# Six-layer windowed-attention transformer with gated feed-forward, software-pipelined over batch entries

A Trainium2 kernel in raw Bass, and a series of changes to it. Each change is traced through the code, then its result is given.

A step is one batch entry of one layer, 24 steps in all. Every engine but `sp` runs the same `iteration(s)` with its own stage functions: the back part of step s (output projection, norm, first feed-forward product), the attention of s+1, the projection of s+2 and the finish (second feed-forward product) of s-1, interleaved over 16 slots. The tensor engine writes four pairs of PSUM banks (`PF`, `PA`, `PO`, `PB`); `act` and `dve` read them, pool forms products in SBUF, and `sp` loads the next layer's weights. The order comes from semaphores that are never lowered: `at(per_step, s, k)` is the count after event k of step s, so every stage must raise exactly the assumed number per step.

## The inputs

The reference program's inputs, by name, type and shape:

~~~text
x: float32 [4, 256, 128]
ctx_768: float32 [4, 256, 96]
L0_attn_Wq: float32 [128, 128]
L0_attn_bq: float32 [128]
L0_attn_Wk: float32 [128, 128]
L0_attn_bk: float32 [128]
L0_attn_Wv: float32 [128, 128]
L0_attn_bv: float32 [128]
L0_attn_Wo: float32 [128, 128]
L0_attn_bo: float32 [128]
L0_xattn_Wq: float32 [128, 128]
L0_xattn_bq: float32 [128]
L0_xattn_Wk: float32 [96, 128]
L0_xattn_bk: float32 [128]
L0_xattn_Wv: float32 [96, 128]
L0_xattn_bv: float32 [128]
L0_ffn_Wqkv: float32 [6, 128, 3072]
L0_ffn_q_scale: float32 [6, 64]
L0_ffn_k_scale: float32 [6, 64]
L0_ffn_Wo: float32 [6, 1024, 128]
L0_ffn_ln_g: float32 [6, 128]
L0_ffn_ln_b: float32 [6, 128]
L0_ffn_W1: float32 [6, 128, 682]
L0_ffn_b1: float32 [6, 682]
L0_ffn_W2: float32 [6, 341, 128]
L0_ffn_b2: float32 [6, 128]
~~~

## The kernel

This version passes the check below. Parts that the changes do not touch are left out, as marked.

~~~python
import numpy as np
import concourse.bass as bass
from concourse import mybir
from contextlib import ExitStack
F32 = mybir.dt.float32
BF16 = mybir.dt.bfloat16
ALU = mybir.AluOpType
ACT = mybir.ActivationFunctionType
AX = mybir.AxisListType
P = 128
B, N, D = 4, 256, 128
T = B * N
DC = 96
DEPTH, HEADS, DH, WIN = 6, 16, 64, 32
INNER = HEADS * DH
QKV = 3 * INNER
FF = int(D * 4 * 2 / 3)
FCH = [128, 128, FF - 256]
NT = N // P
CH = 512
HC = CH // DH
SPAN = P + WIN
STW = SPAN + P
GROUPS = [(0, 3), (3, 6), (6, 9), (9, 12), (12, 14), (14, 16)]
NG = len(GROUPS)
VW = DH + 1
NCOL = 8
EPS = 1e-5
RSQRT_STEPS = 12
RSQRT_MAGIC = float(0x5F3759DF)
BIG = -1.0e30
def build(nc, a, out):
    ctx = ExitStack()
    with ctx:
        ctx.enter_context(nc.allow_low_precision(reason="shift of the softmax is rounded to bf16, and used alike in numerator and sum"))
        def sb(name, shape, dt=F32):
            return ctx.enter_context(nc.sbuf_tensor(name, shape, dt))
        def sem(name):
            return ctx.enter_context(nc.semaphore(name))
# ... lines 40 to 91 left out
        ps = [ctx.enter_context(nc.psum_tensor(f"ps{i}", [P, 512], F32)) for i in range(8)]
        PF = ps[0:2]
        PA = ps[2:4]
        PO = ps[4:6]
        PB = ps[6:8]
# ... lines 97 to 106 left out
        s_raw = sem("raw_ready")
        s_sq = sem("squares_ready")
        s_ssq = sem("ssq_ready")
        s_clamp = sem("ssq_clamped")
        s_rn = sem("rnorm_steps")
        s_rmul = sem("rope_products_ready")
        s_radd = sem("rope_sum_ready")
        s_rope = sem("rope_ready")
        s_v = sem("v_ready")
        s_qkt = sem("qk_t_ready")
        s_negm = sem("negm_ready")
        s_negt = sem("negm_t_ready")
        s_probs = sem("probs_ready")
        s_av = sem("values_weighted")
        s_rsum = sem("rsum_ready")
        s_o = sem("o_ready")
        s_oth = sem("o_t_high_ready")
        s_ot = sem("o_t_ready")
        s_wh = {n: sem(f"{n}_high_ready") for n in ("wqkv", "wo", "w1", "w2")}
# ... lines 126 to 149 left out
        def at(per_step, s, k):
            if type(s) is tuple:
                layer, b = s
                return layer * (B * per_step) + (b * per_step + k + 1)
            return s * per_step + k + 1
        def plus(s, n):
            if type(s) is tuple:
                layer, b = s
                return (layer + (b + n) // B, (b + n) % B) if (b + n) // B else (layer, b + n)
            return s + n
        def batch(s):
            return s[1] if type(s) is tuple else s % B
        def first(s):
            return type(s) is not tuple and s == 0
        def last_step(s):
            return type(s) is not tuple and s == DEPTH * B - 1
        F_USES, A_USES, B_USES = 10, (11, 10), (6, 5)
        OT = [(1, 0), (0, 0), (1, 1), (0, 1)]
        WO_, MEAN, VAR, RSTD, G01, C2, A01 = (0, 2), (1, 2), (0, 3), (1, 3), (0, 4), (1, 4), (0, 5)
        def chunk_of(slot):
            return (slot // 4, slot % 4) if slot < 8 else ((slot - 8) // 2, 4 + slot % 2)
        ROPE_SLOTS = (4, 5, 7, 8, 10, 11, 13, 14)
        FIRST_TURN = 9
        def chunk_use(slot):
            return slot // 2 if slot < 10 else 6
        def turn_use(n):
            return 5 if n < 2 else 6 + n // 2
        def last_layer(s):
            return type(s) is not tuple and s >= (DEPTH - 1) * B
        def has_next(s):
            return type(s) is tuple or layer_of(s) + 1 < DEPTH
        def layer_of(s):
            return s[0] if type(s) is tuple else s // B
        def rsqrt_guess(dve, dst, src, minus_half, done, count):
            tsc = nc.vector.tensor_scalar
            bits = lambda ap: ap.bitcast(mybir.dt.int32)
            tsc(bits(dst), bits(src), 1, None, ALU.logical_shift_right).then_inc(done, 1)
            tsc(minus_half, src, -0.5, None, ALU.mult).then_inc(done, 1)
            dve.wait_ge(done, count(0))
            tsc(bits(dst), bits(dst), -1.0, RSQRT_MAGIC, ALU.mult, ALU.add).then_inc(done, 1)
        def rsqrt(dve, dst, src, scratch, done, count):
            tt = nc.vector.tensor_tensor
            minus_half, tmp = scratch
            rsqrt_guess(dve, dst, src, minus_half, done, count)
            for n in range(3):
                dve.wait_ge(done, count(3 * n + 2))
                tt(tmp, dst, dst, ALU.mult).then_inc(done, 1)
                dve.wait_ge(done, count(3 * n + 3))
                tt(tmp, tmp, minus_half, ALU.mult).then_inc(done, 1)
                dve.wait_ge(done, count(3 * n + 4))
                nc.vector.scalar_tensor_tensor(out=dst, in0=tmp, scalar=1.5, in1=dst, op0=ALU.add,
                                               op1=ALU.mult).then_inc(done, 1)
# ... lines 202 to 212 left out
        WQ, WK, WV, WOT, XQ, XK, XV, SAME = range(8)
# ... lines 214 to 221 left out
        E_PE = ["q0", "q1", "k0", "k1", "v0", "v1", "s0", "s1", "att0", "att1", "wo0", "wo1", "mean0", "mean1",
                "var0", "var1", "xk0", "xk1", "xv0", "xv1", "xq0", "xq1", "sc0", "sc1", "sc2", "sc3", "tr0", "tr1", "tr2",
                "tr3", "xo0", "xo1", "xo2", "xo3", "mean2", "mean3", "var2", "var3"]
        E_ACT = ["exp0", "exp1", "exp2", "exp3", "att0", "att1", "sq0", "sq1", "soft0", "soft1", "soft2", "soft3",
                 "tr0", "tr1", "tr2", "tr3", "sq2", "sq3"]
        E_DVE = ["neg0", "neg1", "neg2", "neg3", "pos0", "pos1", "pos2", "pos3", "v0", "v1", "q0", "q1", "k0", "k1",
# ... lines 228 to 230 left out
        F_PE = ["mean0", "mean1", "var0", "var1"]
        F_ACT = ["sq0", "sq1"]
        F_DVE = ["sum0", "sum1", "yc0", "yc1", "var0", "var1", "y0", "y1"]
        N_ENTRY_LOADS = 25
# ... lines 235 to 244 left out
        E_LOADS, C_LOADS = 15 * 16, 5 * 16
# ... lines 246 to 275 left out
            def norm_sums(src, ready, sq_ready, b0, b1):
                for g in range(2):
                    ready(g)
                    done(mm(ps[b0 + g][:, :], mean_w[:, :], half(src, g), start=True, stop=True))
                for g in range(2):
                    sq_ready(g)
                    done(mm(ps[b1 + g][:, :], mean_w[:, :], half(ysq, g), start=True, stop=True))
# ... lines 283 to 376 left out
            def norm(k, b0, b1):
                for g in range(2):
                    pe_did(f"mean{k + g}")
                    if g == 0:
                        dve_did(f"y{k + 1}")
                    done(tt(half(yc, g), half(y, g), ps[b0 + g][:, :], ALU.subtract))
                for g in range(2):
                    pe_did(f"var{k + g}")
                    done(tsc(half(yvar, g), ps[b1 + g][:, :], EPS, None, ALU.add))
            def entry_rsqrt(k):
                dve_did(f"var{k + 1}")
                start = RSQRT_STEPS * (k // 2)
                rsqrt(dve, yrstd, yvar, (y, ysq), e_rstd, lambda i: start + i + 1)
                dve.wait_ge(e_rstd, start + RSQRT_STEPS)
# ... lines 391 to 431 left out
        def entry_gpsimd(pool):
            nc.gpsimd.memset(warm[:, :], 0.0).then_inc(s_zero, 1)
            nc.gpsimd.memset(gate[:, 2, :], 0.0).then_inc(s_zero, 1)
            nc.gpsimd.memset(value[:, 2, :], 0.0).then_inc(s_zero, 1)
            nc.gpsimd.memset(v[:, :, :, :].rearrange("p a t (h e) -> p (a t h) e", e=VW)[:, :, DH:VW], 1.0).then_inc(s_zero, 1)
        def final_tensor(pe):
            dve_did = lambda name: pe.wait_ge(f_dve, F_DVE.index(name) + 1)
            for g in range(2):
                dve_did(f"sum{g}")
                nc.tensor.matmul(ps[g][:, :], mean_w[:, :], half(y, g), start=True, stop=True).then_inc(f_pe, 1)
            for g in range(2):
                pe.wait_ge(f_act, g + 1)
                nc.tensor.matmul(ps[2 + g][:, :], mean_w[:, :], half(ysq, g), start=True, stop=True).then_inc(f_pe, 1)
        def final_scalar(act):
            for g in range(2):
                act.wait_ge(f_dve, F_DVE.index(f"yc{g}") + 1)
                nc.scalar.activation(half(ysq, g), half(yc, g), ACT.Square).then_inc(f_act, 1)
        def final_vector(dve):
# ... lines 450 to 465 left out
        def final_store(eng):
            for g in range(2):
                eng.wait_ge(f_dve, F_DVE.index(f"y{g}") + 1)
                eng.dma_start(out[:, g * CH:(g + 1) * CH], half(y, g)).then_inc(s_out, 16)
            eng.wait_ge(s_out, 32)
        block = ctx.enter_context(nc.Block())
        def iteration(s, turn, back_a, scores, back_b, shift, finish_a, head, back_slot, proj_slot, finish_slot, back_tail, tail,
                      do_back=True, do_finish=True, do_attend=True, do_proj=True):
            for n in range(4):
                if do_back:
                    back_a(s, n)
                if do_attend:
                    if n == 0:
                        turn(plus(s, 1), 7)
                    else:
                        scores(plus(s, 1), n - 1)
            if do_attend:
                scores(plus(s, 1), 3)
            if do_back:
                back_b(s)
            if do_attend:
                shift(plus(s, 1))
            if do_finish:
                finish_a(plus(s, -1))
            for slot in range(HEADS):
                if do_proj:
                    proj_slot(plus(s, 2), slot)
                if do_attend:
                    head(plus(s, 1), slot)
                if do_proj and slot >= FIRST_TURN:
                    turn(plus(s, 2), slot - FIRST_TURN)
                if do_finish:
                    finish_slot(plus(s, -1), slot)
                if do_back:
                    back_slot(s, slot)
            if do_back:
                back_tail(s)
            if do_attend:
                tail(plus(s, 1))
        def run(fori, turn, back_a, scores, back_b, shift, finish_a, head, back_slot, proj_slot, finish_slot, back_tail, tail):
            stages = (turn, back_a, scores, back_b, shift, finish_a, head, back_slot, proj_slot, finish_slot, back_tail, tail)
            for slot in range(HEADS):
# ... lines 508 to 524 left out
        PIECE = 1024
        def pieces(name):
            return range(0, whole[name][0].shape[1], PIECE)
        def split_high(eng, name, layer, last_use):
            w, hi, _, loaded = whole[name]
            eng.wait_ge(loaded, layer * 16 + 16)
            last_use()
            for c in pieces(name):
                end = min(c + PIECE, w.shape[1])
                nc.scalar.copy(hi[:, c:end], w[:, c:end]).then_inc(s_wh[name], 1)
        def split_rest(eng, name, layer):
            w, hi, lo, _ = whole[name]
            n = len(pieces(name))
            for k, c in enumerate(pieces(name)):
                end = min(c + PIECE, w.shape[1])
                eng.wait_ge(s_wh[name], layer * n + (k + 1))
                nc.gpsimd.tensor_tensor(lo[:, c:end], w[:, c:end], hi[:, c:end], ALU.subtract).then_inc(s_ws[name], 1)
        def weight_ready(eng, name, layer):
            n = len(pieces(name))
            eng.wait_ge(s_ws[name], layer * n + n)
        def mm3(out_ap, w, x, start, stop):
            for k, (i, j) in enumerate(((0, 0), (0, 1), (1, 0))):
                last = nc.tensor.matmul(out_ap, w[i], x[j], start=start and k == 0, stop=stop and k == 2,
                                        skip_group_check=True)
            return last
        @block.sync
        def _(sp):
            def load(layer, what):
                if what == "wqkv":
                    sp.dma_start(wqkv[:, :], a["wqkv"][layer, :, :]).then_inc(s_wqkv, 16)
                elif what == "qks":
                    sp.dma_start(qk_scale[:, :], a["qk_scale"][layer, :, :].broadcast_to([P, 4 * DH])).then_inc(s_qks, 16)
                elif what == "wo":
                    sp.dma_start(wo[:, :, :], a["wo"][layer, :, :, :].rearrange("c p n -> p c n")).then_inc(s_wo, 16)
                elif what == "w1":
                    sp.dma_start(w1[:, :], a["w1"][layer, :, :]).then_inc(s_w1, 16)
                elif what == "w2":
                    sp.dma_start(w2[:, :, :], a["w2"][layer, :, :, :].rearrange("c p n -> p c n")).then_inc(s_w2, 16)
                elif what == "cols":
                    sp.dma_start(cols[:, :], a["cols"][layer, :, :]).then_inc(s_cols, 16)
                elif what == "b2":
                    sp.dma_start(b2[:, :], a["b2"][layer, :, :]).then_inc(s_b2, 16)
            entry_loads(sp)
            for what in ("wqkv", "qks", "wo", "w1", "w2", "cols", "b2"):
                load(0, what)
            with sp.Fori(0, DEPTH - 1) as layer:
                weight_ready(sp, "wqkv", layer)
                load(layer + 1, "wqkv")
                sp.wait_ge(s_rot, layer + 1)
                load(layer + 1, "qks")
                for what in ("wo", "w1", "w2"):
                    weight_ready(sp, what, layer)
                    load(layer + 1, what)
                sp.wait_ge(s_value, at(3, (layer, B - 1), 2))
                load(layer + 1, "cols")
                sp.wait_ge(s_x2, at(1, (layer, B - 1), 0) + 1)
                load(layer + 1, "b2")
            final_store(sp)
        @block.tensor
        def _(pe):
            mm = nc.tensor.matmul
            def front_bank_read(s, bank, use):
                if use == 0:
                    if not first(s):
                        pe.wait_ge(s_qkt, at(8, s, 6 + bank) - 8)
                elif use in (6, 8, 9):
                    pe.wait_ge(s_qkt, at(8, s, 2 * max(use - 7, 0) + bank))
                else:
                    before = bank + (10 if use == 7 else 2 * (use - 1))
                    if before < 8:
                        pe.wait_ge(s_sq, at(8, s, before))
                    else:
                        pe.wait_ge(s_v, at(4, s, before - 8))
            def proj_slot(s, slot):
                if slot >= 12:
                    return
                b = batch(s)
                t, c = chunk_of(slot)
                if slot == 0:
                    pe.wait_ge(s_xss, B if first(s) else at(1, s, 0))
                    if b == 0:
                        weight_ready(pe, "wqkv", layer_of(s))
                bank, use = slot % 2, chunk_use(slot)
                front_bank_read(s, bank, use)
                mm3(PF[bank][:, :], [xs_s[:, i, b, t * P:(t + 1) * P] for i in range(2)],
                    [wqkv_s[:, i, c * CH:(c + 1) * CH] for i in range(2)], True, True).then_inc(pf_full[bank], 1)
            def turn(s, n):
                t, c = divmod(n, 4)
                bank, use = n % 2, turn_use(n)
                pe.wait_ge(s_rope, at(8, s, n))
                front_bank_read(s, bank, use)
                for j in range(4):
                    last = nc.tensor.transpose(PF[bank][:, j * P:(j + 1) * P],
                                               rope[:, t, c * CH + j * P:c * CH + (j + 1) * P], ident[:, :])
                last.then_inc(pf_full[bank], 1)
            def scores(s, n):
                t, par = divmod(n, 2)
                qk_b = qk_b2[:, batch(s) % 2]
                if n == 0:
                    pe.wait_ge(s_qkt, at(8, s, 7))
                if t == 1:
                    pe.wait_ge(s_negm, at(4, s, par))
                elif not first(s):
                    pe.wait_ge(s_probs, at(HEADS, s, 14 + par) - HEADS)
                mm(PA[par][:, :], identb[:, :], mask_q[:, t, :], start=True, stop=False, skip_group_check=True)
                r = 64 * par
                for hh in range(8):
                    for u in range(4):
                        w = 4 * t + u
                        lo = max(w - 1, 0) * WIN
                        n = (w + 1) * WIN - lo
                        last = mm(PA[par][32 * u:32 * u + 32, hh * 64 + 64 - n:hh * 64 + 64],
                                  qk_b[r:r + 64, 0, hh, w * WIN:(w + 1) * WIN],
                                  qk_b[r:r + 64, 1, hh, lo:lo + n], start=False, stop=(hh == 7 and u == 3),
                                  skip_group_check=True)
                last.then_inc(pa_full[par], 1)
            def shift(s):
                pe.wait_ge(s_negm, at(4, s, 3))
                for t in range(NT):
                    last = nc.tensor.transpose(negt_ps[0:HEADS, t * P:(t + 1) * P], negm[:, t, :], identb[:, :])
                last.then_inc(pa_full[0], 1)
            def head(s, h):
                par, hh = h % 2, h // 2
                r = 64 * par
                qk_t = qk_t2[:, batch(s) % 2]
                bank = PA[par]
                if h < 2:
                    pe.wait_ge(s_negt, at(1, s, 0))
                else:
                    pe.wait_ge(s_probs, at(HEADS, s, h - 2))
                mm(bank[:, 0:STW], pick[:, h, :], shift_k[:, :], start=True, stop=False, skip_group_check=True)
                mm(bank[:, 0:SPAN], qk_t[r:r + 64, 1, hh, 0:P], qk_t[r:r + 64, 0, hh, 0:SPAN],
                   start=False, stop=False, skip_group_check=True)
                mm(bank[:, SPAN:STW], qk_t[r:r + 64, 1, hh, P:N], qk_t[r:r + 64, 0, hh, P:N],
                   start=False, stop=True, skip_group_check=True).then_inc(pa_full[par], 1)
                if h > 0:
                    weigh(s, h - 1)
# ... lines 662 to 677 left out
            def tail(s):
                weigh(s, HEADS - 1)
            def back_a(s, n):
                if n == 0:
                    pe.wait_ge(s_o, at(NG, s, 2))
                elif n == 2:
                    pe.wait_ge(s_o, at(NG, s, NG - 1))
                half, t = divmod(n, 2)
                bank = OT[n][0]
                if n >= 2:
                    pe.wait_ge(s_ot, at(4, s, n - 2))
                elif first(s):
                    pe.wait_ge(s_x2, 1)
                else:
                    pe.wait_ge(s_value, at(3, plus(s, -1), (0, 2)[n]))
                for j in range(4):
                    c = half * 4 + j
                    last = nc.tensor.transpose(PB[bank][:, j * P:(j + 1) * P], o[:, t, c * P:(c + 1) * P], ident[:, :])
                last.then_inc(pb_full[bank], 1)
            def back_b(s):
                pe.wait_ge(s_ot, at(4, s, 3))
                if batch(s) == 0:
                    weight_ready(pe, "wo", layer_of(s))
                for c in range(8):
                    last = mm3(PB[0][:, 0:N], [wo_s[:, i, c, :] for i in range(2)], [o_t[:, i, c, :] for i in range(2)],
                               c == 0, c == 7)
                last.then_inc(pb_full[0], 1)
            def expand(bank, col, c, gate_part):
                m, w0 = FCH[c], gate_part * FF + c * P
                return mm3(PB[bank][0:m, col:col + N], [w1_s[:, i, w0:w0 + m] for i in range(2)],
                           [xg_s[:, i, :] for i in range(2)], True, True)
            def back_slot(s, slot):
                if slot == 1:
                    pe.wait_ge(s_x1, at(1, s, 0))
                    mm(PB[1][:, 0:N], mean_w[:, :], xs_f[:, :], start=True, stop=True).then_inc(pb_full[1], 1)
                elif slot == 4:
                    pe.wait_ge(s_xsq, at(1, s, 0))
                    pe.wait_ge(s_xt, at(1, s, 0))
                    for t in range(NT):
                        last = mm(PB[0][:, t:t + 1], xsq[:, t * P:(t + 1) * P], mean_w[:, 0:1], start=True, stop=True,
                                  skip_group_check=True)
                    last.then_inc(pb_full[0], 1)
                elif slot == 9:
                    pe.wait_ge(s_rstd, at(RSQRT_STEPS, s, RSQRT_STEPS - 1))
                    for t in range(NT):
                        last = mm(PB[1][:, t * P:(t + 1) * P], rstd[:, t:t + 1].broadcast_to([P, P]), ident[:, :],
                                  start=True, stop=True, skip_group_check=True)
                    last.then_inc(pb_full[1], 1)
                elif slot == 13:
                    pe.wait_ge(s_xgs, at(2, s, 1))
                    if not first(s):
                        pe.wait_ge(s_x2, at(1, s, 0))
                    if batch(s) == 0:
                        weight_ready(pe, "w1", layer_of(s))
                    expand(0, 0, 0, 1)
                    expand(0, N, 1, 1).then_inc(pb_full[0], 1)
                elif slot == 14:
                    expand(1, 0, 2, 1)
                    expand(1, N, 2, 0).then_inc(pb_full[1], 1)
                elif slot == 15:
                    pe.wait_ge(s_gate, at(3, s, 1))
                    expand(0, 0, 0, 0)
                    expand(0, N, 1, 0).then_inc(pb_full[0], 1)
            def finish_slot(s, slot):
                if slot == 8:
                    pe.wait_ge(s_hids, at(1, s, 0))
                    if batch(s) == 0:
                        weight_ready(pe, "w2", layer_of(s))
                    if last_step(s):
                        pe.wait_ge(s_value, at(3, s, 2))
                    else:
                        pe.wait_ge(s_var, at(1, plus(s, 1), 0))
                    for c in range(3):
                        m = FCH[c]
                        last = mm3(PB[0][:, 0:N], [w2_s[0:m, i, c, :] for i in range(2)],
                                   [hid_s[0:m, i, c, :] for i in range(2)], c == 0, c == 2)
                    last.then_inc(s_ffo, 1)
            nothing = lambda *_: None
            entry_tensor(pe)
# ... lines 757 to 761 left out
        def _(act):
            fn = nc.scalar.activation
            def proj_slot(s, slot):
                if slot == 12 and batch(s) == B - 1 and has_next(s):
                    split_high(act, "wqkv", layer_of(s) + 1, lambda: act.wait_ge(pf_full[1], at(F_USES, s, 6)))
                if slot >= 12:
                    return
                t, c = chunk_of(slot)
                bank, use = slot % 2, chunk_use(slot)
                act.wait_ge(pf_full[bank], at(F_USES, s, use))
                if c < 4:
                    n = t * 4 + c
                    if not (first(s) and n < 4):
                        act.wait_ge(s_rmul, at(8, s, n) - 4)
                    nc.scalar.copy(raw[:, c * CH:(c + 1) * CH], PF[bank][:, :]).then_inc(s_raw, 1)
                    if not (first(s) and n < 2):
                        act.wait_ge(s_ssq, at(8, s, n) - 2)
                    fn(sq[:, n % 2, :], PF[bank][:, :], ACT.Square).then_inc(s_sq, 1)
                else:
                    h0 = (c - 4) * HC
                    dst = v[:, batch(s) % 2, t, h0 * VW:(h0 + HC) * VW].rearrange("p (h e) -> p h e", e=VW)[:, :, 0:DH]
                    nc.scalar.copy(dst, PF[bank][:, :].rearrange("p (h e) -> p h e", e=DH)).then_inc(s_v, 1)
            def turn(s, n):
                t, c = divmod(n, 4)
                par = n % 2
                qk_t, qk_b = qk_t2[:, batch(s) % 2], qk_b2[:, batch(s) % 2]
                act.wait_ge(pf_full[par], at(F_USES, s, turn_use(n)))
                src = PF[par][:, :].rearrange("p (j t) -> p j t", j=4)
                j0 = (c % 2) * 4
                nc.scalar.copy(qk_b[:, c // 2, j0:j0 + 4, t * P:(t + 1) * P], src)
                nc.scalar.copy(qk_t[:, c // 2, j0:j0 + 4, t * P:(t + 1) * P], src).then_inc(s_qkt, 1)
            def back_a(s, n):
                half, t = divmod(n, 2)
                bank, use = OT[n]
                act.wait_ge(pb_full[bank], at(B_USES[bank], s, use))
                nc.scalar.copy(o_t[:, 0, half * 4:half * 4 + 4, t * P:(t + 1) * P],
                               PB[bank][:, :].rearrange("p (j t) -> p j t", j=4)).then_inc(s_oth, 1)
            def head(s, h):
                par, hh = h % 2, h // 2
                use = (3 if par == 0 else 2) + hh
                act.wait_ge(pa_full[par], at(A_USES[par], s, use))
                if not (first(s) and h < 4):
                    act.wait_ge(s_av, at(HEADS, s, h) - 4)
                fn(probs[:, h % 4, :], PA[par][:, 0:STW], ACT.Exp).then_inc(s_probs, 1)
            def back_slot(s, slot):
                if slot == 3:
                    act.wait_ge(s_xc, at(1, s, 0))
                    fn(xsq[:, :], xc[:, :], ACT.Square).then_inc(s_xsq, 1)
                elif slot in (14, 15):
                    if batch(s) == 0 and slot == 14:
                        act.wait_ge(s_cols, layer_of(s) * 16 + 16)
                    if slot == 14 and not first(s):
                        act.wait_ge(s_hids, at(1, plus(s, -1), 0))
                    (bank, use), chunks = (G01, (0, 1)) if slot == 14 else (C2, (2,))
                    act.wait_ge(pb_full[bank], at(B_USES[bank], s, use))
                    for c in chunks:
                        m, col = FCH[c], c % 2 * N
                        fn(gate[0:m, c, :], PB[bank][0:m, col:col + N], ACT.Identity, bias=cols[0:m, 5 + c:6 + c]).then_inc(s_gate, 1)
                if slot == 15 and batch(s) == B - 1 and has_next(s):
                    for name, use in (("wo", WO_), ("w1", A01)):
                        split_high(act, name, layer_of(s) + 1,
                                   lambda: act.wait_ge(pb_full[0], at(B_USES[0], s, use[1])))
            def finish_a(s):
                act.wait_ge(s_gate, at(3, s, 2))
                flat = gate[:, :, :].rearrange("p c n -> p (c n)")
                fn(flat, flat, ACT.Gelu).then_inc(s_gelu, 1)
                if not last_step(s):
                    fn(warm[:, :], warm[:, :], ACT.Exp, scale=0.0)
                act.wait_ge(s_hid, at(1, s, 0))
                if not first(s):
                    act.wait_ge(s_ffo, at(1, s, 0) - 1)
                nc.scalar.copy(hid_s[:, 0].rearrange("p c n -> p (c n)"),
                               gate[:, :, :].rearrange("p c n -> p (c n)")).then_inc(s_hidh, 1)
            def finish_slot(s, slot):
                if slot == 10:
                    b = batch(s)
                    if not last_layer(s):
                        act.wait_ge(s_xsa, at(1, plus(s, B), 0))
                        nc.scalar.copy(xs_s[:, 0, b, :], xs_a[:, b, :]).then_inc(s_xsh, 1)
                    if b == B - 1 and has_next(s):
                        split_high(act, "w2", layer_of(s) + 1, lambda: act.wait_ge(s_ffo, at(1, s, 0)))
            nothing = lambda *_: None
            entry_scalar(act)
            for name in ("wqkv", "wo", "w1", "w2"):
                split_high(act, name, 0, lambda: None)
            act.wait_ge(s_xsa, B)
            for b in range(B):
                nc.scalar.copy(xs_s[:, 0, b, :], xs_a[:, b, :]).then_inc(s_xsh, 1)
            run(act.Fori, turn, back_a, nothing, nothing, nothing, finish_a, head, back_slot, proj_slot, finish_slot, nothing, nothing)
            final_scalar(act)
        @block.vector
        def _(dve):
            tt, tsc = nc.vector.tensor_tensor, nc.vector.tensor_scalar
            def combine(s, n):
                t, c = divmod(n, 4)
                ch = rope[:, t, c * CH:(c + 1) * CH]
                dve.wait_ge(s_rmul, at(8, s, n))
                tt(ch, ch, rope_b[:, c * CH:(c + 1) * CH], ALU.add).then_inc(s_radd, 1)
            def normalise(s, n):
                t, c = divmod(n, 4)
                if c == 0:
                    dve.wait_ge(s_rn, at(2 * RSQRT_STEPS, s, RSQRT_STEPS * (t + 1) - 1))
                dve.wait_ge(s_radd, at(8, s, n))
                ch3 = rope[:, t, c * CH:(c + 1) * CH].rearrange("p (h e) -> p h e", e=DH)
                tt(ch3, ch3, rnorm[:, t, c * HC:(c + 1) * HC].unsqueeze(2).broadcast_to([P, HC, DH]),
                   ALU.mult).then_inc(s_rope, 1)
            def proj_slot(s, slot):
                if slot == 0 and batch(s) == 0:
                    dve.wait_ge(s_qks, layer_of(s) * 16 + 16)
                    if not first(s):
                        dve.wait_ge(s_rmul, at(8, s, 0) - 1)
                    tt(rot[:, :, :], rot_base[:, :, :], qk_scale[:, :].unsqueeze(1).broadcast_to([P, NT, 4 * DH]),
                       ALU.mult).then_inc(s_rot, 1)
                if slot < 8:
                    n = slot
                    t, c = divmod(n, 4)
                    dve.wait_ge(s_sq, at(8, s, n))
                    nc.vector.tensor_reduce(ssq[:, t, c * HC:(c + 1) * HC], sq[:, n % 2, :].rearrange("p (h e) -> p h e", e=DH),
                                            AX.X, ALU.add).then_inc(s_ssq, 1)
                if slot in (3, 9):
                    t = slot // 8
                    dve.wait_ge(s_ssq, at(8, s, 4 * t + 3))
                    tsc(ssq_c[:, t, :], ssq[:, t, :], 1e-24, None, ALU.max).then_inc(s_clamp, 1)
                    dve.wait_ge(s_clamp, at(2, s, t))
                    if not first(s):
                        dve.wait_ge(s_rope, at(8, s, 4 * t + 3) - 8)
                    rsqrt(dve, rnorm[:, t, :], ssq_c[:, t, :], (minus_half_ssq[:, t, :], rn_tmp[:, :]), s_rn,
                          lambda i: at(2 * RSQRT_STEPS, s, RSQRT_STEPS * t + i))
                if slot in ROPE_SLOTS:
                    n = ROPE_SLOTS.index(slot)
                    combine(s, n)
                    normalise(s, n)
            def back_a(s, n):
                half, t = divmod(n, 2)
                bank = OT[n][0]
                out_cols = slice(half * 4, half * 4 + 4), slice(t * P, (t + 1) * P)
                dve.wait_ge(s_oth, at(4, s, n))
                tt(o_t[:, 1, out_cols[0], out_cols[1]], PB[bank][:, :].rearrange("p (j t) -> p j t", j=4),
                   o_t[:, 0, out_cols[0], out_cols[1]], ALU.subtract).then_inc(s_ot, 1)
            def scores(s, n):
                t, par = divmod(n, 2)
                dve.wait_ge(pa_full[par], at(A_USES[par], s, t))
                nc.vector.tensor_reduce(negm[:, t, :].rearrange("p (h two) -> p two h", two=2)[:, par, :],
                                        PA[par][:, :].rearrange("p (h k) -> p h k", h=8), AX.X, ALU.max,
                                        negate=True).then_inc(s_negm, 1)
            def shift(s):
                dve.wait_ge(pa_full[0], at(A_USES[0], s, 2))
                nc.vector.tensor_copy(shift_k[0:HEADS, 0:SPAN], negt_ps[0:HEADS, 0:SPAN])
                nc.vector.tensor_copy(shift_k[0:HEADS, SPAN:STW], negt_ps[0:HEADS, P:N]).then_inc(s_negt, 1)
            def evacuate(s, g):
                lo, hi = GROUPS[g]
                n = hi - lo
                dve.wait_ge(s_av, at(HEADS, s, hi - 1))
                src = PO[g % 2][:, 0:NT * n * VW].rearrange("p (t h e) -> p t h e", t=NT, e=VW)
                nc.vector.reciprocal(rsum[:, :, lo:hi], src[:, :, :, DH]).then_inc(s_rsum, 1)
                dve.wait_ge(s_rsum, at(NG, s, g))
                tt(o[:, :, lo * DH:hi * DH].rearrange("p t (h e) -> p t h e", e=DH), src[:, :, :, 0:DH],
                   rsum[:, :, lo:hi].unsqueeze(3).broadcast_to([P, NT, n, DH]), ALU.mult).then_inc(s_o, 1)
            def head(s, h):
                for g, (lo, hi) in enumerate(GROUPS[:-1]):
                    if h == hi + 1:
                        evacuate(s, g)
            def tail(s):
                evacuate(s, NG - 1)
            def shifted(dst, bank, b, op):
                op(dst[0:64, :], bank[0:64, 0:N], x_t[0:64, b, :])
                return op(dst[64:P, 1:N], bank[64:P, 0:N - 1], x_t[64:P, b, 0:N - 1])
            def back_b(s):
                b = batch(s)
                dve.wait_ge(pb_full[0], at(B_USES[0], s, WO_[1]))
                shifted(xs_f, PB[0], b, lambda d, p, x: tt(d, p, x, ALU.add)).then_inc(s_x1, 1)
            def back_slot(s, slot):
# ... lines 934 to 937 left out
                if slot == 2:
                    dve.wait_ge(pb_full[1], at(B_USES[1], s, MEAN[1]))
                    tt(xc[:, :], xs_f[:, :], PB[1][:, 0:N], ALU.subtract).then_inc(s_xc, 1)
                elif slot == 6:
                    dve.wait_ge(pb_full[0], at(B_USES[0], s, VAR[1]))
                    tsc(var[:, :], PB[0][:, 0:NT], EPS, None, ALU.add).then_inc(s_var, 1)
                    dve.wait_ge(s_var, at(1, s, 0))
                    if not first(s):
                        dve.wait_ge(pb_full[1], at(B_USES[1], s, RSTD[1]) - B_USES[1])
                    rsqrt(dve, rstd[:, :], var[:, :], (minus_half_var[:, :], rstd_tmp[:, :]), s_rstd,
                          lambda i: at(RSQRT_STEPS, s, i))
                elif slot == 11:
                    dve.wait_ge(pb_full[1], at(B_USES[1], s, RSTD[1]))
                    tt(xc[:, :], xc[:, :], PB[1][:, 0:N], ALU.mult).then_inc(s_xn, 1)
                    dve.wait_ge(s_xn, at(1, s, 0))
                    if b == 0:
                        dve.wait_ge(s_cols, layer_of(s) * 16 + 16)
                    tsc(xc[:, :], xc[:, :], cols[:, 0:1], cols[:, 1:2], ALU.mult, ALU.add).then_inc(s_xg, 1)
                    dve.wait_ge(s_xg, at(1, s, 0))
                    nc.vector.tensor_copy(xg_s[:, 0, :], xc[:, :]).then_inc(s_xgs, 1)
                    dve.wait_ge(s_xgs, at(2, s, 0))
                    tt(xg_s[:, 1, :], xc[:, :], xg_s[:, 0, :], ALU.subtract).then_inc(s_xgs, 1)
                elif slot == 15:
                    values(s, C2, (2,))
            def back_tail(s):
                values(s, A01, (0, 1))
            def values(s, where, chunks):
                bank, use = where
                dve.wait_ge(pb_full[bank], at(B_USES[bank], s, use))
                if where == C2:
                    dve.wait_ge(s_gate, at(3, s, 2))
                    if not first(s):
                        dve.wait_ge(s_hid, at(1, plus(s, -1), 0))
                for c in chunks:
                    m, col = FCH[c], N if c else 0
                    tsc(value[0:m, c, :], PB[bank][0:m, col:col + N], cols[0:m, 2 + c:3 + c], None, ALU.add).then_inc(s_value, 1)
            def finish_slot(s, slot):
                if slot == 9:
                    b = batch(s)
                    dve.wait_ge(s_ffo, at(1, s, 0))
                    if b == 0:
                        dve.wait_ge(s_b2, layer_of(s) * 16 + 16)
                    add = lambda d, p, x, bias: nc.vector.scalar_tensor_tensor(out=d, in0=p, scalar=bias, in1=x,
                                                                              op0=ALU.add, op1=ALU.add)
                    if not last_layer(s):
                        add(xs_a[0:64, b, :], PB[0][0:64, 0:N], x_t[0:64, b, :], b2[0:64, :])
                        add(xs_a[64:P, b, 1:N], PB[0][64:P, 0:N - 1], x_t[64:P, b, 0:N - 1], b2[64:P, :]).then_inc(s_xsa, 1)
                        dve.wait_ge(s_xsa, at(1, plus(s, B), 0))
                    add(x_t[:, b, :], PB[0][:, 0:N], x_t[:, b, :], b2[:, :]).then_inc(s_x2, 1)
            nothing = lambda *_: None
# ... lines 988 to 992 left out
        def _(pool):
            tt = nc.gpsimd.tensor_tensor
            def products(s, t, c):
                n = t * 4 + c
                kind = c // 2
                if n == 0 and batch(s) == 0:
                    pool.wait_ge(s_rot, layer_of(s) + 1)
                pool.wait_ge(s_raw, at(8, s, n))
                if not first(s):
                    pool.wait_ge(pf_full[n % 2], at(F_USES, s, turn_use(n)) - F_USES)
                ch = slice(c * CH, (c + 1) * CH)
                if not (first(s) and n < 4):
# ... lines 1005 to 1013 left out
                tt(b3[:, :, hf:DH], x3[:, :, 0:hf], tb[:, :, hf:DH].broadcast_to([P, HC, hf]), ALU.mult).then_inc(s_rmul, 1)
            def proj_slot(s, slot):
                if 1 <= slot < 9:
                    products(s, *divmod(slot - 1, 4))
                if slot == 13 and batch(s) == B - 1 and has_next(s):
                    split_rest(pool, "wqkv", layer_of(s) + 1)
            def back_slot(s, slot):
                if slot == 15 and batch(s) == B - 1 and has_next(s):
                    for name in ("wo", "w1"):
                        split_rest(pool, name, layer_of(s) + 1)
            def finish_a(s):
                pool.wait_ge(s_gelu, at(1, s, 0))
                pool.wait_ge(s_value, at(3, s, 2))
                tt(gate[:, :, :], gate[:, :, :], value[:, :, :], ALU.mult).then_inc(s_hid, 1)
                pool.wait_ge(s_hidh, at(1, s, 0))
                tt(hid_s[:, 1], gate[:, :, :], hid_s[:, 0], ALU.subtract).then_inc(s_hids, 1)
            def finish_slot(s, slot):
                if slot == 12:
                    b = batch(s)
                    if not last_layer(s):
                        pool.wait_ge(s_xsh, at(1, plus(s, B), 0))
                        tt(xs_s[:, 1, b, :], xs_a[:, b, :], xs_s[:, 0, b, :], ALU.subtract).then_inc(s_xss, 1)
                    if b == B - 1 and has_next(s):
                        split_rest(pool, "w2", layer_of(s) + 1)
            nothing = lambda *_: None
            entry_gpsimd(pool)
            for name in ("wqkv", "wo", "w1", "w2"):
# ... lines 1041 to 1046 left out
def tables():
# ... lines 1048 to 1062 left out
    later = np.tile(win, (4, 1))
    start = later.copy()
    start[0:WIN, 0:WIN] = BIG
    mask_q = np.stack([np.tile(start, (1, 8)), np.tile(later, (1, 8))], 1).astype(bf)
# ... lines 1067 to 1087 left out
def kernel(**inputs):
# ... lines 1089 to 1092 left out
    A, X, L = "L0_attn_", "L0_xattn_", "L0_ffn_"
# ... lines 1094 to 1115 left out
    for name, x in arrays.items():
        x = np.ascontiguousarray(x)
        data[f"in_{name}"] = x
        aps[name] = nc.dram_tensor(f"in_{name}", x.shape, mybir.dt.from_np(x.dtype), kind="ExternalInput").ap()
    out = nc.dram_tensor("out_t", (D, T), F32, kind="ExternalOutput").ap()
# ... lines 1121 to 1124 left out
~~~

## The check

Each version is built for the chip and then run in the instruction-level simulator with its race detector on. The run must end, and the outputs must be finite and agree with the reference within bounds. A version can fail by a data race (a PSUM bank conflict among them), a semaphore race, a deadlock, NaN or inf, wrong values, a read of memory that it has not written, or a refusal by the build. The simulator fills memory that was never written with NaN and refuses most reads of bytes that still belong to an earlier tile.

## Change 1, to the kernel above

~~~diff
--- before.py
+++ after.py
@@ -818,9 +818,9 @@
                         m, col = FCH[c], c % 2 * N
                         fn(gate[0:m, c, :], PB[bank][0:m, col:col + N], ACT.Identity, bias=cols[0:m, 5 + c:6 + c]).then_inc(s_gate, 1)
                 if slot == 15 and batch(s) == B - 1 and has_next(s):
-                    for name, use in (("wo", WO_), ("w1", A01)):
+                    for name, (bank, use) in (("wo", WO_), ("w1", A01)):
                         split_high(act, name, layer_of(s) + 1,
-                                   lambda: act.wait_ge(pb_full[0], at(B_USES[0], s, use[1])))
+                                   lambda: act.wait_ge(pb_full[bank], at(B_USES[bank], s, use)))
             def finish_a(s):
                 act.wait_ge(s_gate, at(3, s, 2))
                 flat = gate[:, :, :].rearrange("p c n -> p (c n)")
@@ -833,7 +833,7 @@
                 nc.scalar.copy(hid_s[:, 0].rearrange("p c n -> p (c n)"),
                                gate[:, :, :].rearrange("p c n -> p (c n)")).then_inc(s_hidh, 1)
             def finish_slot(s, slot):
-                if slot == 10:
+                if slot == 13:
                     b = batch(s)
                     if not last_layer(s):
                         act.wait_ge(s_xsa, at(1, plus(s, B), 0))
~~~

The change unpacks the bank and use of each entry in `back_slot`'s weight loop into the wait given to `split_high`, and moves the scalar engine's `finish_slot` work from slot 10 to slot 13. Two things are to be checked: whether the lambda sees the `bank` and `use` that belong to `name` when `split_high` calls it, and whether pool's slot-12 wait on `s_xsh` holds up nothing `act` needs before slot 13.

`split_high` calls `last_use()` in its own body, before its copies, so the lambda runs while the loop still stands on the entry it was built for. The entries are `WO_` = (0, 2) and `A01` = (0, 5). With `B_USES[0]` = 6 the waits ask for the third and sixth `pb_full[0]` count of the step. Those belong to `back_b`, which reads `wo_s`, and to slot 15, the step's last reader of `w1_s`. The gate reads that use the earlier `bank` stand before the loop, so each wait gets its own pair.

Pool's `products` calls fall in slots 1 to 8, ahead of its slot-12 wait. In slots 9 to 13 `act` needs `pf_full` and `pa_full` from the tensor engine, whose turns 0 to 4 need `s_rope` from `dve`, which needs those products. It also needs `s_xsa`, raised by `dve` in slot 9 after `s_ffo`. The `s_xss` count that pool holds back is first awaited in slot 0 of the next iteration. So `act` reaches slot 13 and raises `s_xsh`.

Verdict: it passes the check.

Result: the version passed the check.

## Change 2, on top of change 1

~~~diff
--- before.py
+++ after.py
@@ -113,6 +113,7 @@
         s_radd = sem("rope_sum_ready")
         s_rope = sem("rope_ready")
         s_v = sem("v_ready")
+        s_qkb = sem("qk_b_ready")
         s_qkt = sem("qk_t_ready")
         s_negm = sem("negm_ready")
         s_negt = sem("negm_t_ready")
@@ -163,9 +164,9 @@
             return type(s) is not tuple and s == 0
         def last_step(s):
             return type(s) is not tuple and s == DEPTH * B - 1
-        F_USES, A_USES, B_USES = 10, (11, 10), (6, 5)
-        OT = [(1, 0), (0, 0), (1, 1), (0, 1)]
-        WO_, MEAN, VAR, RSTD, G01, C2, A01 = (0, 2), (1, 2), (0, 3), (1, 3), (0, 4), (1, 4), (0, 5)
+        F_USES, A_USES, B_USES = 10, (11, 10), (5, 6)
+        OT = [(0, 0), (1, 0), (0, 1), (1, 1)]
+        WO_, MEAN, VAR, RSTD, G01, C2, A01 = (0, 2), (1, 2), (0, 3), (1, 3), (1, 4), (0, 4), (1, 5)
         def chunk_of(slot):
             return (slot // 4, slot % 4) if slot < 8 else ((slot - 8) // 2, 4 + slot % 2)
         ROPE_SLOTS = (4, 5, 7, 8, 10, 11, 13, 14)
@@ -472,13 +473,12 @@
         def iteration(s, turn, back_a, scores, back_b, shift, finish_a, head, back_slot, proj_slot, finish_slot, back_tail, tail,
                       do_back=True, do_finish=True, do_attend=True, do_proj=True):
             for n in range(4):
+                if do_attend and n == 0:
+                    turn(plus(s, 1), 7)
                 if do_back:
                     back_a(s, n)
-                if do_attend:
-                    if n == 0:
-                        turn(plus(s, 1), 7)
-                    else:
-                        scores(plus(s, 1), n - 1)
+                if do_attend and n > 0:
+                    scores(plus(s, 1), n - 1)
             if do_attend:
                 scores(plus(s, 1), 3)
             if do_back:
@@ -488,10 +488,12 @@
             if do_finish:
                 finish_a(plus(s, -1))
             for slot in range(HEADS):
-                if do_proj:
+                if do_proj and slot < FIRST_TURN:
                     proj_slot(plus(s, 2), slot)
                 if do_attend:
                     head(plus(s, 1), slot)
+                if do_proj and slot >= FIRST_TURN:
+                    proj_slot(plus(s, 2), slot)
                 if do_proj and slot >= FIRST_TURN:
                     turn(plus(s, 2), slot - FIRST_TURN)
                 if do_finish:
@@ -576,6 +578,7 @@
                     weight_ready(sp, what, layer)
                     load(layer + 1, what)
                 sp.wait_ge(s_value, at(3, (layer, B - 1), 2))
+                sp.wait_ge(s_gate, at(3, (layer, B - 1), 2))
                 load(layer + 1, "cols")
                 sp.wait_ge(s_x2, at(1, (layer, B - 1), 0) + 1)
                 load(layer + 1, "b2")
@@ -621,7 +624,7 @@
                 t, par = divmod(n, 2)
                 qk_b = qk_b2[:, batch(s) % 2]
                 if n == 0:
-                    pe.wait_ge(s_qkt, at(8, s, 7))
+                    pe.wait_ge(s_qkb, at(8, s, 7))
                 if t == 1:
                     pe.wait_ge(s_negm, at(4, s, par))
                 elif not first(s):
@@ -725,26 +728,27 @@
                     last.then_inc(pb_full[1], 1)
                 elif slot == 13:
                     pe.wait_ge(s_xgs, at(2, s, 1))
+                    if batch(s) == 0:
+                        weight_ready(pe, "w1", layer_of(s))
+                    expand(1, 0, 0, 1)
+                    expand(1, N, 1, 1).then_inc(pb_full[1], 1)
+                elif slot == 14:
                     if not first(s):
                         pe.wait_ge(s_x2, at(1, s, 0))
-                    if batch(s) == 0:
-                        weight_ready(pe, "w1", layer_of(s))
-                    expand(0, 0, 0, 1)
-                    expand(0, N, 1, 1).then_inc(pb_full[0], 1)
-                elif slot == 14:
-                    expand(1, 0, 2, 1)
-                    expand(1, N, 2, 0).then_inc(pb_full[1], 1)
+                    expand(0, 0, 2, 1)
+                    expand(0, N, 2, 0).then_inc(pb_full[0], 1)
                 elif slot == 15:
                     pe.wait_ge(s_gate, at(3, s, 1))
-                    expand(0, 0, 0, 0)
-                    expand(0, N, 1, 0).then_inc(pb_full[0], 1)
+                    expand(1, 0, 0, 0)
+                    expand(1, N, 1, 0).then_inc(pb_full[1], 1)
             def finish_slot(s, slot):
                 if slot == 8:
                     pe.wait_ge(s_hids, at(1, s, 0))
                     if batch(s) == 0:
                         weight_ready(pe, "w2", layer_of(s))
                     if last_step(s):
-                        pe.wait_ge(s_value, at(3, s, 2))
+                        pe.wait_ge(s_value, at(3, s, 0))
+                        pe.wait_ge(s_gate, at(3, s, 2))
                     else:
                         pe.wait_ge(s_var, at(1, plus(s, 1), 0))
                     for c in range(3):
@@ -788,7 +792,7 @@
                 act.wait_ge(pf_full[par], at(F_USES, s, turn_use(n)))
                 src = PF[par][:, :].rearrange("p (j t) -> p j t", j=4)
                 j0 = (c % 2) * 4
-                nc.scalar.copy(qk_b[:, c // 2, j0:j0 + 4, t * P:(t + 1) * P], src)
+                nc.scalar.copy(qk_b[:, c // 2, j0:j0 + 4, t * P:(t + 1) * P], src).then_inc(s_qkb, 1)
                 nc.scalar.copy(qk_t[:, c // 2, j0:j0 + 4, t * P:(t + 1) * P], src).then_inc(s_qkt, 1)
             def back_a(s, n):
                 half, t = divmod(n, 2)
@@ -946,7 +950,7 @@
                         dve.wait_ge(pb_full[1], at(B_USES[1], s, RSTD[1]) - B_USES[1])
                     rsqrt(dve, rstd[:, :], var[:, :], (minus_half_var[:, :], rstd_tmp[:, :]), s_rstd,
                           lambda i: at(RSQRT_STEPS, s, i))
-                elif slot == 11:
+                elif slot == 10:
                     dve.wait_ge(pb_full[1], at(B_USES[1], s, RSTD[1]))
                     tt(xc[:, :], xc[:, :], PB[1][:, 0:N], ALU.mult).then_inc(s_xn, 1)
                     dve.wait_ge(s_xn, at(1, s, 0))
@@ -972,7 +976,7 @@
                     m, col = FCH[c], N if c else 0
                     tsc(value[0:m, c, :], PB[bank][0:m, col:col + N], cols[0:m, 2 + c:3 + c], None, ALU.add).then_inc(s_value, 1)
             def finish_slot(s, slot):
-                if slot == 9:
+                if slot == 12:
                     b = batch(s)
                     dve.wait_ge(s_ffo, at(1, s, 0))
                     if b == 0:
@@ -1028,7 +1032,7 @@
                 pool.wait_ge(s_hidh, at(1, s, 0))
                 tt(hid_s[:, 1], gate[:, :, :], hid_s[:, 0], ALU.subtract).then_inc(s_hids, 1)
             def finish_slot(s, slot):
-                if slot == 12:
+                if slot == 13:
                     b = batch(s)
                     if not last_layer(s):
                         pool.wait_ge(s_xsh, at(1, plus(s, B), 0))
~~~

The change swaps the `PB` bank roles, signals the `qk_b` copy through a new `s_qkb`, and moves several calls and slots. Two things are to be checked: whether every `head` read of `qk_t` is ordered after its copy in `turn` now that `scores` waits on `s_qkb`, and whether each reuse of a `PB` bank follows its last reader with counts that match `B_USES`.

In `turn`, `act` raises `s_qkb` after the `qk_b` copy and `s_qkt` after the `qk_t` copy. Of the two, `scores` reads only `qk_b`. The Trainium skill ("PSUM — Partial Sum Buffer") states that the ScalarE queue is strict FIFO, so `s_qkb` of turn 7 covers the `qk_t` copies of turns 0 to 6. Turn 7 writes `qk_t[:, 1, 4:8, P:N]`, first read by head 8 (`hh` = 4). Head 8 waits for `s_probs` of head 6, which `act` issues after turn 7. Every read is ordered.

Bank 0 counts transposes 0 and 2, `WO_`, `VAR`, `C2`: five. Bank 1 counts transposes 1 and 3, `MEAN`, `RSTD`, `G01`, `A01`: six, as `B_USES` = (5, 6). Bank 0's reuses wait on `s_ot`, `s_x1` with `s_xt`, `s_var`, `s_x2`, and the first `s_value`, which `dve` raises after `s_gate` reaches 3. Bank 1's wait on `s_ot`, `s_xsq`, `s_xgs`, the second `s_gate` and the third `s_value`. `dve` raises `s_x2` in slot 12, before slot 14 needs it.

Verdict: it passes the check.

Result: the version passed the check.

## Change 3, on top of change 2

~~~diff
--- before.py
+++ after.py
@@ -488,12 +488,10 @@
             if do_finish:
                 finish_a(plus(s, -1))
             for slot in range(HEADS):
-                if do_proj and slot < FIRST_TURN:
+                if do_proj:
                     proj_slot(plus(s, 2), slot)
                 if do_attend:
                     head(plus(s, 1), slot)
-                if do_proj and slot >= FIRST_TURN:
-                    proj_slot(plus(s, 2), slot)
                 if do_proj and slot >= FIRST_TURN:
                     turn(plus(s, 2), slot - FIRST_TURN)
                 if do_finish:
@@ -651,6 +649,8 @@
                 r = 64 * par
                 qk_t = qk_t2[:, batch(s) % 2]
                 bank = PA[par]
+                if h == 0:
+                    pe.wait_ge(s_qkt, at(8, s, 7))
                 if h < 2:
                     pe.wait_ge(s_negt, at(1, s, 0))
                 else:
@@ -693,6 +693,8 @@
                     pe.wait_ge(s_x2, 1)
                 else:
                     pe.wait_ge(s_value, at(3, plus(s, -1), (0, 2)[n]))
+                    if n == 0:
+                        pe.wait_ge(s_gate, at(3, plus(s, -1), 2))
                 for j in range(4):
                     c = half * 4 + j
                     last = nc.tensor.transpose(PB[bank][:, j * P:(j + 1) * P], o[:, t, c * P:(c + 1) * P], ident[:, :])
~~~

The change puts `proj_slot` back ahead of `head` in every slot and adds tensor-engine waits on `s_qkt` in `head` and `s_gate` in `back_a`. Two things are to be checked: whether `proj_slot` in slots 9 to 11 waits on nothing that is produced only after that slot's `head`, and whether the awaited `s_qkt` and `s_gate` counts are reached without further progress of the tensor engine.

On the tensor engine, slot 9 uses bank 1 with use 4, and `front_bank_read` waits for `s_sq` of n = 7, raised by `act` in slot 7. Slots 10 and 11 have use 6 and wait for `s_qkt` of turns 0 and 1, copied by `act` in slots 9 and 10. `act` itself waits there on `pf_full` of these very products. `dve` in slot 9 needs its own eighth `s_ssq`; in slots 10 and 11 it needs `s_rmul` for n = 4 and 5, from pool's slots 5 and 6. No wait asks for the same slot's `head`.

Turn 7 stands at the top of `iteration`, ahead of `scores`. `act` needs its `pf_full[1]` count, the step's tenth, to raise the eighth `s_qkt`. The `s_gate` count is the third of the previous step, raised by `act` in slot 15 from the `C2` product of slot 14, earlier on the tensor queue. The first step takes the `s_x2` branch instead. Both counts arrive while the tensor engine stands still.

Verdict: it passes the check.

Result: the version passed the check.

## Change 4, to the kernel above

~~~diff
--- before.py
+++ after.py
@@ -493,6 +493,8 @@
                 if do_attend:
                     head(plus(s, 1), slot)
                 if do_proj and slot >= FIRST_TURN:
+                    proj_slot(plus(s, 2), slot)
+                if do_proj and slot >= FIRST_TURN:
                     turn(plus(s, 2), slot - FIRST_TURN)
                 if do_finish:
                     finish_slot(plus(s, -1), slot)
@@ -576,6 +578,7 @@
                     weight_ready(sp, what, layer)
                     load(layer + 1, what)
                 sp.wait_ge(s_value, at(3, (layer, B - 1), 2))
+                sp.wait_ge(s_gate, at(3, (layer, B - 1), 2))
                 load(layer + 1, "cols")
                 sp.wait_ge(s_x2, at(1, (layer, B - 1), 0) + 1)
                 load(layer + 1, "b2")
~~~

The change adds a `proj_slot` call after `head` for slots from `FIRST_TURN` on, and makes the sync engine wait on `s_gate` before it reloads `cols`. Two things are to be checked: whether the `proj_slot` calls of one step raise `pf_full` and `s_v` by the amounts that `F_USES` and `at` assume, and whether the awaited `s_gate` count covers the layer's last read of `cols` by `act`.

`iteration` now calls `proj_slot` twice in slots 9 to 15. Slot 10 runs twice on bank 0, slots 9 and 11 twice on bank 1: 11 and 12 `pf_full` counts against `F_USES` = 10, and 7 `s_v` counts against 4. That place fails. The `s_gate` wait is sound: count three is `act`'s chunk-2 gate in slot 15, its last `cols` read of the layer.

`dve` breaks in slot 9. Slot 3 and the first slot-9 call bring `s_clamp` to `at(2, s, 1)`. The second call rewrites `ssq_c[:, 1, :]`, and its `dve.wait_ge(s_clamp, at(2, s, t))` is already met, so `rsqrt_guess` reads `ssq_c` unordered after that write. The Trainium skill ("VectorE: DVE Perf Modes") denies that the pipeline drain protects such a read. Both writes hold the same clamp, so this read alone would not harm a chip. The tensor engine's second call stands behind head 9, which waits for an exp that `act` issues after the last square `dve` needs; if that call came first, its rewrite of `PF[1]`, which `act` may still be reading for `v`, would be a data race too.

Verdict: it fails with a data race.

Result: the version failed with a data race.

~~~text
RaceCondition: Single-core race (core 0)
READ(ssq_c) without proper synchronization with prior op WRITE(ssq_c) which is DVE instruction #182, but this READ is only synchronized with DVE instructions through #180.
Prior Instruction I-6517 : DVE TensorScalarPtr wait:S[ssq_ready]>=16 out=[dt.float32@ssq_c_set+32:[[64, 128], [1, 32]]] in=[dt.float32@ssq_set+32:[[64, 128], [1, 32]], 0.000000000000000000000001] op0=AluOpType.max reverse0=False op1=AluOpType.bypass reverse1=False apply_transpose=False is_tensor_scalar_addr=False is_scalar_tensor_tensor=False is_tensor_tensor_scan=False negate_second_output=False  update:S[ssq_clamped]++1
[cut]
~~~

## Change 5, on top of change 2

~~~diff
--- before.py
+++ after.py
@@ -651,6 +651,8 @@
                 r = 64 * par
                 qk_t = qk_t2[:, batch(s) % 2]
                 bank = PA[par]
+                if h == 0:
+                    pe.wait_ge(s_qkt, at(8, s, 7))
                 if h < 2:
                     pe.wait_ge(s_negt, at(1, s, 0))
                 else:
@@ -693,6 +695,8 @@
                     pe.wait_ge(s_x2, 1)
                 else:
                     pe.wait_ge(s_value, at(3, plus(s, -1), (0, 2)[n]))
+                    if n == 0:
+                        pe.wait_ge(s_gate, at(3, plus(s, -1), 2))
                 for j in range(4):
                     c = half * 4 + j
                     last = nc.tensor.transpose(PB[bank][:, j * P:(j + 1) * P], o[:, t, c * P:(c + 1) * P], ident[:, :])
~~~

The change adds two tensor-engine waits, on `s_qkt` before the first `head` of a step and on `s_gate` before the first `back_a` transpose. Two things are to be checked: whether `act` can raise `s_qkt` to the count of `turn` 7 without anything from that `head` or later, and whether the `s_gate` count of the previous step is reached before `back_a` must run.

`act` runs `turn(plus(s, 1), 7)` at the top of `iteration`. Ahead of it lie its slot-15 waits of the previous iteration, on `pb_full[0]` for `C2` and `pb_full[1]` for `A01`, both raised by earlier tensor work. The turn itself waits for `pf_full[1]`, the tenth count of the step, which comes from the tensor engine's turn 7. That turn needs `s_rope` of n = 7, from `dve`'s slot 14, and `s_qkt` of turn 5. On the tensor queue it precedes `scores`, `back_b`, `shift` and every `head`. So the eighth `s_qkt` comes without `head`.

`s_gate` rises twice in slot 14 and once in slot 15, so the awaited count is the chunk-2 gate of the previous step. `act` makes it from `PB[0]` after `pb_full[0]` of slot 14. In `values`, `dve` waits for that same third count before it raises the first `s_value` of the step. `back_a` at n = 0 already awaits that `s_value`, so the new wait finds its count reached.

Verdict: it passes the check.

Result: the version passed the check.

## Change 6, on top of change 2

~~~diff
--- before.py
+++ after.py
@@ -651,6 +651,8 @@
                 r = 64 * par
                 qk_t = qk_t2[:, batch(s) % 2]
                 bank = PA[par]
+                if h == 0:
+                    pe.wait_ge(s_qkt, at(8, s, 7))
                 if h < 2:
                     pe.wait_ge(s_negt, at(1, s, 0))
                 else:
@@ -693,6 +695,8 @@
                     pe.wait_ge(s_x2, 1)
                 else:
                     pe.wait_ge(s_value, at(3, plus(s, -1), (0, 2)[n]))
+                    if n == 0:
+                        pe.wait_ge(s_gate, at(3, plus(s, -1), 2))
                 for j in range(4):
                     c = half * 4 + j
                     last = nc.tensor.transpose(PB[bank][:, j * P:(j + 1) * P], o[:, t, c * P:(c + 1) * P], ident[:, :])
@@ -968,10 +972,8 @@
             def values(s, where, chunks):
                 bank, use = where
                 dve.wait_ge(pb_full[bank], at(B_USES[bank], s, use))
-                if where == C2:
-                    dve.wait_ge(s_gate, at(3, s, 2))
-                    if not first(s):
-                        dve.wait_ge(s_hid, at(1, plus(s, -1), 0))
+                if where == C2 and not first(s):
+                    dve.wait_ge(s_hid, at(1, plus(s, -1), 0))
                 for c in chunks:
                     m, col = FCH[c], N if c else 0
                     tsc(value[0:m, c, :], PB[bank][0:m, col:col + N], cols[0:m, 2 + c:3 + c], None, ALU.add).then_inc(s_value, 1)
~~~

The change adds tensor-engine waits on `s_qkt` in `head` and `s_gate` in `back_a`, and drops the vector engine's wait on `s_gate` in `values`. Two things are to be checked: whether the `act` and `dve` reads of `PB[0]` for `C2` are ordered as far as a shared PSUM bank requires, and whether every later overwrite of `PB[0]` follows the read for `gate` chunk 2.

For gate chunk 2 `act` reads 85 partitions, columns 0 to 255, of `PB[0]`, as `C2` = (0, 4). `dve` reads value chunk 2 from the same 85 partitions, columns 256 to 511. `PB[0]` is 512 fp32 columns, one 2048-byte bank. Both wait for the same count, `pb_full[0]` at `at(5, s, 4)`, which is 5 in the first step and is raised by slot 14's second `expand`. The diff takes away the `s_gate` wait that held `dve` until the gate read was done. The `s_hid` wait concerns the previous step and is skipped in the first. Nothing orders the two reads. The Trainium skill ("PSUM — Partial Sum Buffer") counts two engines on one bank and quadrant as a collision, reads against reads and disjoint columns included.

The next write to `PB[0]` is transpose 0 of the following step, which waits for the first `s_value` and the third `s_gate`; the last step's w2 product waits for both too. That place holds. In slot 15 of the first step the two reads can still meet on one bank, and colliding reads return wrong data.

Verdict: it fails with a data race.

Result: the version failed with a data race.

~~~text
PsumBankConflict: PSUM bank conflict (core 0): Activation READ(ps6) and the earlier DVE READ(ps6) both use PSUM bank 6, partitions 0-31, and nothing orders them: the earlier instruction is DVE instruction #289 and engine Activation is only synchronized with DVE instructions through #284. Two engines may not access one 2048-byte PSUM bank within the same 32-partition quadrant at the same time, reads included and whether or not their bytes overlap (here partitions 0-84 on DVE and 0-84 on Activation): the bank is one single-ported RAM per partition and the hardware does not arbitrate. On trn2 the NEFF runs to completion and NRT reports TRAINIUM_NC_ERROR_TYPE_PSUM_COLLISION (NRT_EXEC_COMPLETED_WITH_ERR, code 1004), a colliding read can return corrupted data and a colliding Activation or DVE write is mostly dropped; measured for every pairing of a PE write, an Activation read or write and a DVE read or write in one block, clean across quadrants and across banks. Order the two with a semaphore wait, or put them on different banks. (neuron-cc's scheduler fences such pairs, in a pass concourse does not run; Tile serializes the accesses to each PSUM bank.)
[cut]
~~~

## Change 7, on top of change 2

~~~diff
--- before.py
+++ after.py
@@ -651,6 +651,8 @@
                 r = 64 * par
                 qk_t = qk_t2[:, batch(s) % 2]
                 bank = PA[par]
+                if h == 0:
+                    pe.wait_ge(s_qkt, at(8, s, 7))
                 if h < 2:
                     pe.wait_ge(s_negt, at(1, s, 0))
                 else:
@@ -693,6 +695,8 @@
                     pe.wait_ge(s_x2, 1)
                 else:
                     pe.wait_ge(s_value, at(3, plus(s, -1), (0, 2)[n]))
+                    if n == 0:
+                        pe.wait_ge(s_gate, at(3, plus(s, -1), 2))
                 for j in range(4):
                     c = half * 4 + j
                     last = nc.tensor.transpose(PB[bank][:, j * P:(j + 1) * P], o[:, t, c * P:(c + 1) * P], ident[:, :])
@@ -837,7 +841,7 @@
                 nc.scalar.copy(hid_s[:, 0].rearrange("p c n -> p (c n)"),
                                gate[:, :, :].rearrange("p c n -> p (c n)")).then_inc(s_hidh, 1)
             def finish_slot(s, slot):
-                if slot == 13:
+                if slot == 10:
                     b = batch(s)
                     if not last_layer(s):
                         act.wait_ge(s_xsa, at(1, plus(s, B), 0))
@@ -950,7 +954,7 @@
                         dve.wait_ge(pb_full[1], at(B_USES[1], s, RSTD[1]) - B_USES[1])
                     rsqrt(dve, rstd[:, :], var[:, :], (minus_half_var[:, :], rstd_tmp[:, :]), s_rstd,
                           lambda i: at(RSQRT_STEPS, s, i))
-                elif slot == 10:
+                elif slot == 11:
                     dve.wait_ge(pb_full[1], at(B_USES[1], s, RSTD[1]))
                     tt(xc[:, :], xc[:, :], PB[1][:, 0:N], ALU.mult).then_inc(s_xn, 1)
                     dve.wait_ge(s_xn, at(1, s, 0))
~~~

The change adds tensor-engine waits on `s_qkt` and `s_gate`, moves `act`'s `finish_slot` work from slot 13 to 10, and moves `dve`'s normalisation in `back_slot` from slot 10 to 11. Two things are to be checked: whether `dve` can raise `s_xsa` in slot 12 without anything `act` issues after its slot-10 wait, and whether `s_xgs` is reached before the tensor engine's slot 13 needs it.

`dve` raises `s_xsa` in slot 12 after `s_ffo`, the tensor engine's slot-8 product. On the way, its slot 10 evacuates heads 6 to 8 once `s_av` counts head 8, weighed under head 9. Slots 10 and 11 need pool's `s_rmul`, and slot 11 needs `pb_full[1]` at `RSTD`, from the tensor engine's slot 9. Head 9, the slot-9 product and turn 0 need from `act` the exps of heads 7 and 8 (the latter for `weigh`), `s_sq` of n = 7 and the first `s_v`, from slots 7 and 8. In slot 10 `act` issues `head`, `proj_slot` and `turn` ahead of `finish_slot`. So nothing behind its `s_xsa` wait is required.

`s_xgs` rises twice in `dve`'s slot 11, fed by the `RSTD` product of slot 9, which follows `s_rstd` from slot 6. No tensor work beyond slot 9 is needed for it, so slot 13's wait for `at(2, s, 1)` is met. The `PB[1]` read of `xc` precedes both counts, so `G01` overwrites a bank already read.

Verdict: it passes the check.

Result: the version passed the check.

## Change 8, on top of change 2

~~~diff
--- before.py
+++ after.py
@@ -651,6 +651,8 @@
                 r = 64 * par
                 qk_t = qk_t2[:, batch(s) % 2]
                 bank = PA[par]
+                if h == 0:
+                    pe.wait_ge(s_qkt, at(8, s, 7))
                 if h < 2:
                     pe.wait_ge(s_negt, at(1, s, 0))
                 else:
@@ -693,6 +695,8 @@
                     pe.wait_ge(s_x2, 1)
                 else:
                     pe.wait_ge(s_value, at(3, plus(s, -1), (0, 2)[n]))
+                    if n == 0:
+                        pe.wait_ge(s_gate, at(3, plus(s, -1), 2))
                 for j in range(4):
                     c = half * 4 + j
                     last = nc.tensor.transpose(PB[bank][:, j * P:(j + 1) * P], o[:, t, c * P:(c + 1) * P], ident[:, :])
@@ -728,27 +732,26 @@
                     last.then_inc(pb_full[1], 1)
                 elif slot == 13:
                     pe.wait_ge(s_xgs, at(2, s, 1))
+                    if not first(s):
+                        pe.wait_ge(s_x2, at(1, s, 0))
                     if batch(s) == 0:
                         weight_ready(pe, "w1", layer_of(s))
-                    expand(1, 0, 0, 1)
-                    expand(1, N, 1, 1).then_inc(pb_full[1], 1)
+                    expand(0, 0, 0, 1)
+                    expand(0, N, 1, 1).then_inc(pb_full[0], 1)
                 elif slot == 14:
-                    if not first(s):
-                        pe.wait_ge(s_x2, at(1, s, 0))
-                    expand(0, 0, 2, 1)
-                    expand(0, N, 2, 0).then_inc(pb_full[0], 1)
+                    expand(1, 0, 2, 1)
+                    expand(1, N, 2, 0).then_inc(pb_full[1], 1)
                 elif slot == 15:
                     pe.wait_ge(s_gate, at(3, s, 1))
-                    expand(1, 0, 0, 0)
-                    expand(1, N, 1, 0).then_inc(pb_full[1], 1)
+                    expand(0, 0, 0, 0)
+                    expand(0, N, 1, 0).then_inc(pb_full[0], 1)
             def finish_slot(s, slot):
                 if slot == 8:
                     pe.wait_ge(s_hids, at(1, s, 0))
                     if batch(s) == 0:
                         weight_ready(pe, "w2", layer_of(s))
                     if last_step(s):
-                        pe.wait_ge(s_value, at(3, s, 0))
-                        pe.wait_ge(s_gate, at(3, s, 2))
+                        pe.wait_ge(s_value, at(3, s, 2))
                     else:
                         pe.wait_ge(s_var, at(1, plus(s, 1), 0))
                     for c in range(3):
~~~

The change adds tensor-engine waits on `s_qkt` and `s_gate`, and has `back_slot` issue its `expand` products to banks 0, 1, 0, with the `s_x2` wait at slot 13. Two things are to be checked: whether those banks and their `pb_full` increments agree with `G01`, `C2`, `A01` and `B_USES`, and whether the last step's `s_value` wait covers all reads of `PB[0]` before `finish_slot` overwrites it.

The constants stay `G01` = (1, 4), `C2` = (0, 4), `A01` = (1, 5), `B_USES` = (5, 6). The tensor engine now raises `pb_full[0]` for transposes 0 and 2, `WO_`, `VAR`, slots 13 and 15: six. `pb_full[1]` gets transposes 1 and 3, `MEAN`, `RSTD`, slot 14: five. In the first step slots 13 and 14 bring each to 5. `act` in slot 14 waits `pb_full[1]` at 5, reads bank 1, which holds chunk 2, and raises `s_gate` to 2. That frees slot 15's `expand(0, 0, 0, 0)` and `expand(0, N, 1, 0)` into `PB[0]`. `act`'s slot-15 wait, `pb_full[0]` at 5, was met by slot 13, so it reads `PB[0]` with nothing to order it against those writes.

The third `s_value` would cover all reads, since `dve` waits for `s_gate` at 3 before the first. But `A01` needs `pb_full[1]` at 6; the sixth is the next step's transpose 1, which waits for that third `s_value`: a deadlock. It closes in the next step, so the bank collision in slot 15 is met first.

Verdict: it fails with a data race.

Result: the version failed with a data race.

~~~text
PsumBankConflict: PSUM bank conflict (core 0): Activation READ(ps6) and the earlier PE WRITE(ps6) both use PSUM bank 6, partitions 0-31, and nothing orders them: the earlier instruction is PE instruction #802 and engine Activation is only synchronized with PE instructions through #796. Two engines may not access one 2048-byte PSUM bank within the same 32-partition quadrant at the same time, reads included and whether or not their bytes overlap (here partitions 0-127 on PE and 0-84 on Activation): the bank is one single-ported RAM per partition and the hardware does not arbitrate. On trn2 the NEFF runs to completion and NRT reports TRAINIUM_NC_ERROR_TYPE_PSUM_COLLISION (NRT_EXEC_COMPLETED_WITH_ERR, code 1004), a colliding read can return corrupted data and a colliding Activation or DVE write is mostly dropped; measured for every pairing of a PE write, an Activation read or write and a DVE read or write in one block, clean across quadrants and across banks. Order the two with a semaphore wait, or put them on different banks. (neuron-cc's scheduler fences such pairs, in a pass concourse does not run; Tile serializes the accesses to each PSUM bank.)
[cut]
~~~
